# A change to a kernel

A Trainium2 kernel in raw Bass. Each change is traced through the code before it is run; then its result is given, and at the end why.

## The inputs

From the reference program:

~~~python
kernel_name = 'mk_perceiver_d1_seqx_r8_eab2a7'
~~~

The reference program's inputs, by name, type and shape:

~~~text
x: float32 [1, 128, 512]
ctx_4096: float32 [1, 2048, 512]
L0_attn_w_qkv: float32 [6144, 512]
L0_attn_w_dense: float32 [512, 4096]
L0_ffn_W_gate: float16 [1792, 512]
L0_ffn_W_up: float16 [1792, 512]
L0_ffn_W_down: float16 [512, 1792]
~~~

## The kernel

This version passes the check below.

~~~python
from contextlib import ExitStack
import concourse.bass as bass
from concourse import mybir
ALU = mybir.AluOpType
ACT = mybir.ActivationFunctionType
AX_X = mybir.AxisListType.X
F32 = mybir.dt.float32
F32R = mybir.dt.float32r
F16 = mybir.dt.float16
BF16 = mybir.dt.bfloat16
U32 = mybir.dt.uint32
P = 128
TB = 4
RAW_SLOTS = 6
EARLY_SLOTS = 3
AHEAD = 4
WT_SLOTS = 12
TP_BANKS = 3
TURN_SLOTS = 3
TURN_LEAD = 5
LOW_SHARE = 3
ATT_SLOTS = 4
LAST_P, LAST_V = 3, 1
LEAD = 3
EPS = 1e-5
MASKED = -1e30
def plan_blocks(n_ctx, n_kv, n_q):
    blocks = [("ctx", i) for i in range(n_ctx)]
    others = [(kind, i) for i in range(n_kv) for kind in "kv"]
    assert len(others) == AHEAD
    for g in range(AHEAD):
        blocks += [others[g], ("q", g)]
    for g in range(AHEAD, n_q):
        blocks += [("dense", g - AHEAD), ("q", g)]
    return blocks + [("dense", g) for g in range(n_q - AHEAD, n_q)]
def perceiver_layer_kernel(nc: bass.Bass, x, ctx_in, w_qkv, w_dense, w_gate, w_up, w_down, out):
    _, S, D = x.shape
    SK = ctx_in.shape[1]
    HD = w_dense.shape[1]
    M = w_gate.shape[0]
    DH = 128
    KVD = (w_qkv.shape[0] - HD) // 2
    KVH = KVD // DH
    G = HD // KVD
    BW = TB * P
    assert S == P and D == BW and G == TB and SK % BW == 0 and M % (4 * 64) == 0
    SCALE = float(DH) ** -0.5
    NCTX, NKV, NQ = SK // BW, KVD // BW, HD // BW
    BLOCKS = plan_blocks(NCTX, NKV, NQ)
    NB = len(BLOCKS)
    EARLY_BLOCKS = RAW_SLOTS + EARLY_SLOTS
    NU = NB * TB
    last_unit = {k: b * TB + TB - 1 for b, k in enumerate(BLOCKS)}
    by_dve = [BLOCKS[u // TB][0] in "kvq" for u in range(NU)]
    nth = [sum(by_dve[:u]) if by_dve[u] else u - sum(by_dve[:u]) for u in range(NU)]
    tp_units = [u for u in range(NU) if not by_dve[u]]
    turned_units = [u for u in range(NU) if by_dve[u]]
    by_pool = [by_dve[u] and not (u < last_unit["dense", 0] and nth[u] % LOW_SHARE == 0) for u in range(NU)]
    nth_lo = [sum(by_pool[:u]) if by_pool[u] else u - sum(by_pool[:u]) for u in range(NU)]
    PC_IN = D // 4 // 64
    PC_DN = M // 4 // 64
    JG, JD = M // 32, D // 32
    NF = -(-PC_DN // 2)
    with ExitStack() as ctx:
        def sb(name, shape, dt=F32):
            return ctx.enter_context(nc.sbuf_tensor(name, shape, dt))
        def sem(name):
            return ctx.enter_context(nc.semaphore(name))
        raw = sb("raw", [P, RAW_SLOTS, TB, BW])
        wt_hi = sb("wt_hi", [P, WT_SLOTS, BW], F32R)
        wt_lo = sb("wt_lo", [P, WT_SLOTS, BW], F32R)
        ffn_wt = sb("ffn_wt", [P, 3, M * 2])
        turned = sb("turned", [P, TURN_SLOTS, BW])
        x_sb = sb("x_sb", [P, D])
        x1_sb = sb("x1_sb", [P, D])
        xn_sb = sb("xn_sb", [P, D])
        xT_hi = sb("xT_hi", [P, TB, P], F32R)
        xT_lo = sb("xT_lo", [P, TB, P], F32R)
        kT = sb("kT", [P, KVH, P])
        v_hi = sb("v_hi", [P, KVH, P], F32R)
        v_lo = sb("v_lo", [P, KVH, P], F32R)
        qk_sb = sb("qk_sb", [P, BW])
        qT = sb("qT", [P, G * P])
        p_sb = sb("p_sb", [P, G, P])
        pT_hi = sb("pT_hi", [P, G * P], F32R)
        pT_lo = sb("pT_lo", [P, G * P], F32R)
        aT_hi = sb("aT_hi", [P, ATT_SLOTS, G, P], F32R)
        aT_lo = sb("aT_lo", [P, ATT_SLOTS, G, P], F32R)
        ident = sb("ident", [P, P])
        ident_b = sb("ident_b", [P, P], BF16)
        mask = sb("mask", [P, G, P], BF16)
        stats = sb("stats", [P, 3, 6])
        mv = sb("mv", [P, 3, 2])
        rstd = sb("rstd", [P, 3])
        var_eps = sb("var_eps", [P, 3])
        minus_half = sb("minus_half", [P, 1])
        x_max = sb("x_max", [P, NCTX])
        x_negmax = sb("x_negmax", [P, 2])
        x_sum = sb("x_sum", [P, NCTX])
        x_tot = sb("x_tot", [P, 2])
        s_max = sb("s_max", [P, NQ, G])
        s_negmax = sb("s_negmax", [P, NQ, G])
        s_sum = sb("s_sum", [P, NQ, G])
        s_inv = sb("s_inv", [P, NQ, G])
        flat = ffn_wt[:].rearrange("p a b -> p (a b)")
        xp_sb = flat[:, 0:SK].rearrange("p (b n) -> p b n", b=NCTX)
        xpT_sb = flat[:, SK:2 * SK].rearrange("p (b n) -> p b n", b=NCTX)
        early = flat[:, 2 * SK:2 * SK + EARLY_SLOTS * TB * BW].rearrange("p (s t n) -> p s t n", s=EARLY_SLOTS, t=TB)
        def raw_slot(b):
            if b < EARLY_BLOCKS:
                return b, (raw[:, b] if b < RAW_SLOTS else early[:, b - RAW_SLOTS]), None
            s = (b - EARLY_BLOCKS) % RAW_SLOTS
            return s, raw[:, s], (b - EARLY_BLOCKS if b < EARLY_BLOCKS + RAW_SLOTS else b - RAW_SLOTS)
        def raw_count(b):
            before = raw_slot(b)[2]
            parts = 4 if by_dve[TB * b] else 0 if b == 0 else 1
            return 16 * parts + (0 if before is None else raw_count(before))
        GROW = M * 2
        area = raw[:].rearrange("p s t n -> p (s t n)")
        down_at = ((NB - 6 - EARLY_BLOCKS) % RAW_SLOTS) * TB * BW
        down_raw = area[:, down_at:down_at + GROW]
        x2_sb, out_sb = area[:, 0:D], area[:, D:2 * D]
        x3T_hi, x3T_lo = (area[:, n * D:n * D + D // 2].bitcast(F16).rearrange("p (c t) -> p c t", c=TB)
                          for n in (2, 3))
        silu_sb = [area[:, (4 + f) * D:(5 + f) * D] for f in range(NF)]
        h_sb = [area[:, (8 + f) * D:(9 + f) * D] for f in range(NF)]
        assert 12 * D <= down_at and 2 * PC_DN + 2 * NF <= 2 * WT_SLOTS and 2 * NF <= WT_SLOTS
        down_w = [wt_hi[:, k] if k < WT_SLOTS else wt_lo[:, 2 * NF + k - WT_SLOTS] for k in range(2 * PC_DN)]
        hT_hi, hT_lo = wt_lo[:, 0:NF], wt_lo[:, NF:2 * NF]
        bank = [ctx.enter_context(nc.psum_tensor(f"bank{i}", [P, BW], F32)) for i in range(8)]
        tp = bank[0:TP_BANKS]
        x_scores = bank[3:3 + NCTX]
        x_out = bank[7]
        scores, xpose, att_out, dense = bank[4:8]
        def proj_bank(n):
            return dense if n % 2 == 0 and n < 2 * NKV + AHEAD else bank[3]
        raw_landed = [sem(f"raw_landed{i}") for i in range(EARLY_BLOCKS)]
        ctx0_landed = [sem(f"ctx0_landed{c}") for c in range(TB)]
        x_landed = sem("x_landed")
        ffn_landed = [sem(f"ffn_landed{i}") for i in range(3)]
        out_stored = sem("out_stored")
        consts_ready = sem("consts_ready")
        unit_transposed = sem("unit_transposed")
        unit_turned = sem("unit_turned")
        hi_ready = sem("hi_ready")
        lo_ready = sem("lo_ready")
        turned_lo_ready = sem("turned_lo_ready")
        unit_used = sem("unit_used")
        var_ready = sem("var_ready")
        rstd_ready = sem("rstd_ready")
        norm_ready = sem("norm_ready")
        xpose_ready = sem("xpose_ready")
        normT_hi_ready = sem("normT_hi_ready")
        normT_lo_ready = sem("normT_lo_ready")
        qkT_ready = sem("qkT_ready")
        x_negmax_ready = sem("x_negmax_ready")
        x_exp_ready = sem("x_exp_ready")
        x_pT_ready = sem("x_pT_ready")
        x_pT_copied = sem("x_pT_copied")
        x_pv_done = sem("x_pv_done")
        qk_copied = sem("qk_copied")
        v_hi_ready = sem("v_hi_ready")
        v_lo_ready = sem("v_lo_ready")
        scored = sem("scored")
        negmax_ready = sem("negmax_ready")
        exp_ready = sem("exp_ready")
        inv_ready = sem("inv_ready")
        probs_ready = sem("probs_ready")
        pT_ready = sem("pT_ready")
        pT_hi_ready = sem("pT_hi_ready")
        pT_lo_ready = sem("pT_lo_ready")
        att_ready = sem("att_ready")
        aT_hi_ready = sem("aT_hi_ready")
        aT_lo_ready = sem("aT_lo_ready")
        dve_done = sem("dve_done")
        ffn_wt_ready = [sem(f"ffn_wt_ready{i}") for i in range(3)]
        gate_ready = sem("gate_ready")
        up_ready = sem("up_ready")
        silu_ready = sem("silu_ready")
        h_ready = sem("h_ready")
        hT_ready = sem("hT_ready")
        hT_hi_ready = sem("hT_hi_ready")
        down_w_ready = sem("down_w_ready")
        hT_lo_ready = sem("hT_lo_ready")
        down_done = sem("down_done")
        result_ready = sem("result_ready")
        def block_src(kind, i):
            if kind == "dense":
                return w_dense[:, i * BW:(i + 1) * BW].rearrange("(t p) n -> p t n", p=P)
            return ctx_in[0][i * BW:(i + 1) * BW].rearrange("(t p) n -> p t n", p=P)
        def wait_lo(eng, u):
            eng.wait_ge(turned_lo_ready if by_pool[u] else lo_ready, nth_lo[u] + 1)
        def quadrant_src(kind, i, q):
            rows = {"q": w_qkv[0:HD], "k": w_qkv[HD:HD + KVD], "v": w_qkv[HD + KVD:]}[kind]
            return rows[i * BW:(i + 1) * BW, q * P:(q + 1) * P].rearrange("(j b) d -> b j d", b=32)
        def wait_block_used(eng, b):
            if by_dve[TB * b]:
                eng.wait_ge(unit_turned, nth[TB * b + TB - 1] + 1)
            else:
                eng.wait_ge(unit_transposed, nth[TB * b + TB - 1] + 1)
        ffn_raw = [ffn_wt[:, 1, :], ffn_wt[:, 2, :], down_raw]
        ffn_dram = [w_gate, w_up, w_down]
        ffn_pc = [PC_IN, PC_IN, PC_DN]
        ffn_j = [JG, JG, JD]
        ffn_step_j = [512 // (32 * pc) for pc in ffn_pc]
        ffn_ops = [j // s for j, s in zip(ffn_j, ffn_step_j)]
        def ffn_view(w, part):
            return ffn_wt[:, w, :].bitcast(F16).rearrange("p (c n h) -> p c n h", c=ffn_pc[w], h=2)[part]
        PROJ = [k for k in BLOCKS if k[0] in "kvq"]
        QK = [k for k in PROJ if k[0] != "v"]
        COPY, XPOSE, SCORE, INVERSE, PROBS, VALUES = range(6)
        when = {}
        for k in PROJ:
            when[k, COPY], when[k, XPOSE] = last_unit[k] + 1, last_unit[k] + 2
            if k[0] == "q":
                before = ("q", k[1] - 1)
                if k[1] > 0:
                    when[k, XPOSE] = max(when[k, XPOSE], when[before, SCORE] + 1)
                    when[k, COPY] = max(when[k, COPY], when[before, XPOSE] + 1)
                when[k, SCORE] = when[k, XPOSE] + 3
                if k[1] > 0:
                    when[k, SCORE] = max(when[k, SCORE], when[before, PROBS])
                when[k, INVERSE] = when[k, SCORE] + 3
                due_by = last_unit["dense", k[1]] - TB + 1
                when[k, PROBS] = min(when[k, SCORE] + 7, due_by - LAST_P)
                when[k, VALUES] = min(when[k, PROBS] + 3, due_by - LAST_V)
        X_AHEAD = NCTX * TB + TURN_SLOTS
        PV_AHEAD = NCTX * TB + WT_SLOTS
        STEPS = range(NCTX * TB, NU)
        N_LN = 2
        def due(step, stage):
            return [k for k in PROJ if when.get((k, stage)) == step]
        ffn_at = {TB * (NB - 9) + n: (0, n) for n in range(ffn_ops[0])}
        ffn_at |= {TB * (NB - 6) + n: (1, n) for n in range(ffn_ops[1])}
        ffn_at |= {TB * NB - ffn_ops[2] + n: (2, n) for n in range(ffn_ops[2])}
        FFN_AT = EARLY_BLOCKS + RAW_SLOTS
        groups = [min(2, PC_DN - 2 * f) for f in range(NF)]
        gate_bank = [bank[i] for i in (0, 2, 4, 0)]
        up_bank = [bank[i] for i in (1, 3, 6, 1)]
        hT_bank = [bank[i] for i in (5, 2, 5, 2)]
        block = ctx.enter_context(nc.Block())
        @block.sync
        def _(sp):
            sp.dma_start(x_sb[:], x[0]).then_inc(x_landed, 16)
            def load_ffn(w, i):
                pc = ffn_pc[w]
                dst = ffn_raw[w].bitcast(F16).rearrange("p (j d) -> p j d", j=ffn_j[w])
                src = ffn_dram[w][:, i * pc * 64:(i + 1) * pc * 64].rearrange("(j b) d -> b j d", b=32)
                sp.dma_start(dst[32 * i:32 * i + 32], src).then_inc(ffn_landed[w], 16)
            for b, (kind, i) in enumerate(BLOCKS):
                slot, dst, old = raw_slot(b)
                if old is not None and BLOCKS[old][0] == "ctx":
                    sp.wait_ge(x_pv_done, old + 1)
                elif old is not None:
                    wait_block_used(sp, old)
                if 0 <= b - FFN_AT < 8:
                    load_ffn(*divmod(b - FFN_AT, 4))
                if b == NB - 1:
                    for past in (NB - 6, NB - 5):
                        wait_block_used(sp, past)
                    for q in range(4):
                        load_ffn(2, q)
                if by_dve[TB * b]:
                    for q in (0, 2, 1, 3):
                        part = dst[32 * q:32 * q + 32].rearrange("p t n -> p (t n)").rearrange("p (j d) -> p j d", d=P)
                        sp.dma_start(part, quadrant_src(kind, i, q)).then_inc(raw_landed[slot], 16)
                    continue
                src = block_src(kind, i)
                if b == 0:
                    for c in range(TB):
                        s = slice(c * P, (c + 1) * P)
                        sp.dma_start(dst[:, :, s], src[:, :, s]).then_inc(ctx0_landed[c], 16)
                else:
                    sp.dma_start(dst, src).then_inc(raw_landed[slot], 16)
            sp.wait_ge(result_ready, 1)
            sp.dma_start(out[0], out_sb).then_inc(out_stored, 16)
            sp.wait_ge(out_stored, 16)
        CONSTS = 7
        @block.gpsimd
        def _(pool):
            def inverse_root(k):
                pool.wait_ge(var_ready, k + 1)
                nc.gpsimd.tensor_tensor(rstd[:, k:k + 1], var_eps[:, k:k + 1], minus_half[:],
                                        ALU.pow).then_inc(rstd_ready, 1)
            nc.gpsimd.memset(minus_half[:], -0.5).then_inc(consts_ready, 1)
            nc.gpsimd.memset(ident[:], 0.0).then_inc(consts_ready, 1)
            nc.gpsimd.memset(ident_b[:], 0.0).then_inc(consts_ready, 1)
            nc.gpsimd.memset(mask[:], 0.0).then_inc(consts_ready, 1)
            pool.wait_ge(consts_ready, 4)
            for m in (ident, ident_b):
                nc.gpsimd.affine_select(out=m[:], in_=m[:], compare_op=ALU.not_equal, fill=1.0, base=0,
                                        pattern=[[-1, P]], channel_multiplier=1).then_inc(consts_ready, 1)
            nc.gpsimd.affine_select(out=mask[:], in_=mask[:], compare_op=ALU.is_ge, fill=MASKED, base=0,
                                    pattern=[[0, G], [-1, P]], channel_multiplier=1).then_inc(consts_ready, 1)
            done = [0]
            def lows_to(n):
                for u in range(done[0], min(n, NU)):
                    if by_pool[u]:
                        pool.wait_ge(hi_ready, u + 1)
                        nc.gpsimd.tensor_tensor(wt_lo[:, u % WT_SLOTS, :], turned[:, nth[u] % TURN_SLOTS, :],
                                                wt_hi[:, u % WT_SLOTS, :].bitcast(F32),
                                                ALU.subtract).then_inc(turned_lo_ready, 1)
                done[0] = max(done[0], min(n, NU))
            inverse_root(0)
            lows_to(PV_AHEAD)
            inverse_root(1)
            for step in STEPS:
                lows_to(step + LEAD + 1)
                for kind, g in due(step, INVERSE):
                    if kind != "q":
                        continue
                    pool.wait_ge(inv_ready, g + 1)
                    nc.gpsimd.tensor_tensor(p_sb[:], p_sb[:], s_inv[:, g, :].unsqueeze(2).to_broadcast([P, G, P]),
                                            ALU.mult).then_inc(probs_ready, 1)
            inverse_root(2)
        @block.tensor
        def _(pe):
            done = [0]
            def transposes_to(n):
                for u in range(done[0], min(n, NU)):
                    if by_dve[u]:
                        continue
                    b, c = divmod(u, TB)
                    slot, src, _ = raw_slot(b)
                    tp_bank = tp[nth[u] % TP_BANKS]
                    if b == 0:
                        pe.wait_ge(ctx0_landed[c], 16)
                    elif c == 0:
                        pe.wait_ge(raw_landed[slot], raw_count(b))
                    if nth[u] >= TP_BANKS:
                        wait_lo(pe, tp_units[nth[u] - TP_BANKS])
                    for t in range(TB):
                        last = nc.tensor.transpose(tp_bank[:, t * P:(t + 1) * P],
                                                   src[:, t, c * P:(c + 1) * P], ident[:])
                    last.then_inc(unit_transposed, 1)
                done[0] = max(done[0], min(n, NU))
            def transpose4(dst, tile_of, signal):
                for t in range(TB):
                    last = nc.tensor.transpose(dst[:, t * P:(t + 1) * P], tile_of(t), ident[:])
                last.then_inc(signal, 1)
            def left(n):
                kind, i = PROJ[n]
                if kind == "v":
                    pe.wait_ge(v_lo_ready, i + 1)
                else:
                    pe.wait_ge(qk_copied, QK.index(PROJ[n]) + 1)
            def product(u):
                b, c = divmod(u, TB)
                kind, i = BLOCKS[b]
                first, final = c == 0, c == TB - 1
                if kind == "dense":
                    hi, lo, dst = aT_hi[:, i % ATT_SLOTS, c, :], aT_lo[:, i % ATT_SLOTS, c, :], dense
                    first, final = first and i == 0, final and i == NQ - 1
                    if c == 0:
                        pe.wait_ge(aT_lo_ready, i + 1)
                    if first:
                        left(2 * NKV + AHEAD - 2)
                elif kind == "ctx":
                    hi, lo, dst = xT_hi[:, c, :], xT_lo[:, c, :], x_scores[i]
                    if u == 0:
                        pe.wait_ge(normT_lo_ready, 1)
                else:
                    n = PROJ.index((kind, i))
                    hi, lo, dst = xT_hi[:, c, :], xT_lo[:, c, :], proj_bank(n)
                    if c == 0 and n == 0:
                        pe.wait_ge(normT_lo_ready, 2)
                    elif c == 0 and n >= 2:
                        left(n - 1 if proj_bank(n) is proj_bank(n - 1) else n - 2)
                wait_lo(pe, u)
                w_hi, w_lo = wt_hi[:, u % WT_SLOTS, :], wt_lo[:, u % WT_SLOTS, :]
                nc.tensor.matmul(dst[:], hi, w_hi, start=first, stop=False)
                nc.tensor.matmul(dst[:], hi, w_lo, start=False, stop=False)
                nc.tensor.matmul(dst[:], lo, w_hi, start=False, stop=final).then_inc(unit_used, 1)
            pe.wait_ge(consts_ready, CONSTS)
            transposes_to(1)
            pe.wait_ge(norm_ready, 1)
            transpose4(bank[7], lambda t: xn_sb[:, t * P:(t + 1) * P], xpose_ready)
            for u in range(NCTX * TB):
                transposes_to(u + LEAD + 1)
                product(u)
            for b in range(NCTX):
                pe.wait_ge(x_exp_ready, b + 1)
                transpose4(x_scores[b], lambda t: xp_sb[:, b, t * P:(t + 1) * P], x_pT_ready)
            for b in range(NCTX):
                pe.wait_ge(x_pT_copied, b + 1)
                for t in range(TB):
                    mm = nc.tensor.matmul(x_out[:], xpT_sb[:, b, t * P:(t + 1) * P], raw[:, b, t, :],
                                          start=(b == 0 and t == 0), stop=(b == NCTX - 1 and t == TB - 1))
                mm.then_inc(x_pv_done, 1)
            pe.wait_ge(norm_ready, 2)
            transpose4(xpose, lambda t: xn_sb[:, t * P:(t + 1) * P], xpose_ready)
            transposed = {"qk": 0, "probs": 0}
            def xpose_left():
                if transposed["qk"] > 0:
                    pe.wait_ge(qkT_ready, transposed["qk"])
                if transposed["probs"] > 0:
                    pe.wait_ge(pT_lo_ready, transposed["probs"])
            def transpose_qk(j):
                pe.wait_ge(qk_copied, j + 1)
                xpose_left()
                transposed["qk"] += 1
                transpose4(xpose, lambda t: qk_sb[:, t * P:(t + 1) * P], xpose_ready)
            def score(g):
                pe.wait_ge(qkT_ready, QK.index(("q", g)) + 1)
                if g >= 1:
                    pe.wait_ge(exp_ready, G * g)
                nc.tensor.matmul(scores[:], ident_b[:], mask[:].rearrange("p g t -> p (g t)"),
                                 start=True, stop=False)
                for h in range(G):
                    s = slice(h * P, (h + 1) * P)
                    mm = nc.tensor.matmul(scores[:, s], qT[:, s], kT[:, g, :], start=False, stop=(h == G - 1))
                mm.then_inc(scored, 1)
            def transpose_probs(g):
                pe.wait_ge(probs_ready, g + 1)
                xpose_left()
                transposed["probs"] += 1
                transpose4(xpose, lambda t: p_sb[:, t, :], pT_ready)
            def values(g):
                pe.wait_ge(pT_lo_ready, g + 1)
                if g % TB == 0:
                    pe.wait_ge(v_lo_ready, g // TB + 1)
                if g >= 1:
                    pe.wait_ge(aT_lo_ready, g)
                nc.tensor.matmul(att_out[:], v_hi[:, g, :], pT_hi[:], start=True, stop=False)
                nc.tensor.matmul(att_out[:], v_hi[:, g, :], pT_lo[:], start=False, stop=False)
                nc.tensor.matmul(att_out[:], v_lo[:, g, :], pT_hi[:], start=False, stop=True).then_inc(att_ready, 1)
            for step in STEPS:
                transposes_to(step + LEAD + 1)
                for kind, i in due(step, XPOSE):
                    if kind != "v":
                        transpose_qk(QK.index((kind, i)))
                for kind, i in due(step, SCORE):
                    if kind == "q":
                        score(i)
                for kind, i in due(step, PROBS):
                    if kind == "q":
                        transpose_probs(i)
                for kind, i in due(step, VALUES):
                    if kind == "q":
                        values(i)
                product(step)
            pe.wait_ge(norm_ready, 3)
            xpose_left()
            transpose4(xpose, lambda t: xn_sb[:, t * P:(t + 1) * P], xpose_ready)
            def gate_up(f):
                n = 64 * groups[f]
                if f == 0:
                    pe.wait_ge(normT_lo_ready, 3)
                    for w in range(2):
                        pe.wait_ge(ffn_wt_ready[w], ffn_ops[w])
                if f == NF - 1:
                    pe.wait_ge(h_ready, 1)
                for w, dst, signal in ((0, gate_bank[f], gate_ready), (1, up_bank[f], up_ready)):
                    view = ffn_wt[:, w, :].bitcast(F16).rearrange("p (c i m h) -> p c i m h", c=PC_IN, i=4, h=2)
                    for c in range(TB):
                        mv_w = view[:, c // 2, :, 128 * f:128 * f + n, c % 2]
                        o = dst[:, 0:4 * n].rearrange("p (i m) -> p i m", i=4)
                        nc.tensor.matmul(o, x3T_hi[:, c, :], mv_w, start=(c == 0), stop=False)
                        mm = nc.tensor.matmul(o, x3T_lo[:, c, :], mv_w, start=False, stop=(c == TB - 1))
                    mm.then_inc(signal, 1)
            def transpose_h(f):
                pe.wait_ge(h_ready, f + 1)
                if f >= 2:
                    pe.wait_ge(hT_lo_ready, f - 1)
                for t in range(2 * groups[f]):
                    last = nc.tensor.transpose(hT_bank[f][:, t * P:(t + 1) * P], h_sb[f][:, t * P:(t + 1) * P], ident[:])
                last.then_inc(hT_ready, 1)
            def down(f):
                pe.wait_ge(hT_lo_ready, f + 1)
                for t in range(2 * groups[f]):
                    k = 4 * f + t
                    pe.wait_ge(down_w_ready, k + 1)
                    nc.tensor.matmul(x_out[:], hT_hi[:, f, t * P:(t + 1) * P], down_w[k], start=(k == 0), stop=False)
                    mm = nc.tensor.matmul(x_out[:], hT_lo[:, f, t * P:(t + 1) * P], down_w[k], start=False,
                                          stop=(k == 2 * PC_DN - 1))
                if f == NF - 1:
                    mm.then_inc(down_done, 1)
            for f in range(NF + 2):
                if f < NF:
                    gate_up(f)
                if 1 <= f <= NF:
                    transpose_h(f - 1)
                if f >= 2:
                    down(f - 2)
        @block.scalar
        def _(act):
            done = [0]
            def highs_to(n):
                for u in range(done[0], min(n, NU)):
                    if by_dve[u]:
                        act.wait_ge(unit_turned, nth[u] + 1)
                        src = turned[:, nth[u] % TURN_SLOTS, :]
                    else:
                        act.wait_ge(unit_transposed, nth[u] + 1)
                        src = tp[nth[u] % TP_BANKS][:]
                    if u >= WT_SLOTS:
                        act.wait_ge(unit_used, u - WT_SLOTS + 1)
                    nc.scalar.activation(wt_hi[:, u % WT_SLOTS, :], src, ACT.Copy).then_inc(hi_ready, 1)
                done[0] = max(done[0], min(n, NU))
            highs_to(1)
            act.wait_ge(xpose_ready, 1)
            nc.scalar.activation(xT_hi[:].rearrange("p c t -> p (c t)"), bank[7][:], ACT.Copy).then_inc(normT_hi_ready, 1)
            for u in range(NCTX * TB):
                highs_to(u + LEAD + 1)
            highs_to(X_AHEAD)
            act.wait_ge(x_negmax_ready, 1)
            for b in range(NCTX):
                nc.scalar.activation(xp_sb[:, b, :], x_scores[b][:], ACT.Exp, bias=x_negmax[:, 0:1],
                                     accum_out=x_sum[:, b:b + 1]).then_inc(x_exp_ready, 1)
            highs_to(PV_AHEAD)
            act.wait_ge(xpose_ready, 2)
            nc.scalar.activation(xT_hi[:].rearrange("p c t -> p (c t)"), xpose[:], ACT.Copy).then_inc(normT_hi_ready, 1)
            for step in STEPS:
                highs_to(step + LEAD + 1)
                for kind, i in due(step, COPY):
                    act.wait_ge(unit_used, last_unit[kind, i] + 1)
                    src = proj_bank(PROJ.index((kind, i)))
                    if kind == "v":
                        nc.scalar.activation(v_hi[:, TB * i:TB * i + TB, :].rearrange("p h e -> p (h e)"), src[:],
                                             ACT.Copy).then_inc(v_hi_ready, 1)
                    else:
                        j = QK.index((kind, i))
                        act.wait_ge(xpose_ready, N_LN + j)
                        nc.scalar.activation(qk_sb[:], src[:], ACT.Copy).then_inc(qk_copied, 1)
                for kind, i in due(step, XPOSE):
                    if kind == "v":
                        continue
                    act.wait_ge(xpose_ready, N_LN + QK.index((kind, i)) + 1)
                    if kind == "k":
                        dst = kT[:, TB * i:TB * i + TB, :].rearrange("p h t -> p (h t)")
                    else:
                        dst = qT[:]
                        if i >= 1:
                            act.wait_ge(scored, i)
                    nc.scalar.activation(dst, xpose[:], ACT.Copy).then_inc(qkT_ready, 1)
                for kind, i in due(step, SCORE):
                    if kind != "q":
                        continue
                    act.wait_ge(negmax_ready, i + 1)
                    if i >= 1:
                        act.wait_ge(pT_ready, i)
                    for h in range(G):
                        nc.scalar.activation(p_sb[:, h, :], scores[:, h * P:(h + 1) * P], ACT.Exp,
                                             bias=s_negmax[:, i, h:h + 1], scale=SCALE,
                                             accum_out=s_sum[:, i, h:h + 1]).then_inc(exp_ready, 1)
                for kind, i in due(step, PROBS):
                    if kind != "q":
                        continue
                    act.wait_ge(pT_ready, i + 1)
                    if i >= 1:
                        act.wait_ge(att_ready, i)
                    nc.scalar.activation(pT_hi[:], xpose[:], ACT.Copy).then_inc(pT_hi_ready, 1)
                for kind, i in due(step, VALUES):
                    if kind != "q":
                        continue
                    act.wait_ge(att_ready, i + 1)
                    if i >= ATT_SLOTS:
                        act.wait_ge(unit_used, last_unit["dense", i - ATT_SLOTS] + 1)
                    nc.scalar.activation(aT_hi[:, i % ATT_SLOTS].rearrange("p h t -> p (h t)"), att_out[:],
                                         ACT.Copy).then_inc(aT_hi_ready, 1)
            act.wait_ge(xpose_ready, N_LN + len(QK) + 1)
            act.wait_ge(unit_transposed, nth[NU - 1] + 1)
            nc.scalar.activation(x3T_hi.rearrange("p c t -> p (c t)"), xpose[:], ACT.Copy).then_inc(normT_hi_ready, 1)
            act.wait_ge(ffn_wt_ready[2], ffn_ops[2])
            view = ffn_wt[:, 2, :].bitcast(F16).rearrange("p (c n h) -> p c h n", c=PC_DN, h=2)
            def down_weights(k0, k1):
                for k in range(k0, min(k1, 2 * PC_DN)):
                    nc.scalar.activation(down_w[k], view[:, k // 2, k % 2, :], ACT.Copy).then_inc(down_w_ready, 1)
            down_weights(0, 7)
            for f in range(NF + 1):
                if f < NF:
                    n = 256 * groups[f]
                    act.wait_ge(gate_ready, f + 1)
                    nc.scalar.activation(silu_sb[f][:, 0:n], gate_bank[f][:, 0:n], ACT.Silu).then_inc(silu_ready, 1)
                if f >= 1:
                    n = 256 * groups[f - 1]
                    act.wait_ge(hT_ready, f)
                    nc.scalar.activation(hT_hi[:, f - 1, 0:n], hT_bank[f - 1][:, 0:n], ACT.Copy).then_inc(hT_hi_ready, 1)
                down_weights(7 + 3 * f, 10 + 3 * f)
        @block.vector
        def _(dve):
            chain = [0]
            def link(ins):
                chain[0] += 1
                ins.then_inc(dve_done, 1)
                dve.wait_ge(dve_done, chain[0])
            done = [0]
            turns_done = [0]
            def turns_to(n):
                for u in range(turns_done[0], min(n, NU)):
                    if not by_dve[u]:
                        continue
                    b, c = divmod(u, TB)
                    slot, src, _ = raw_slot(b)
                    if c == 0:
                        dve.wait_ge(raw_landed[slot], raw_count(b))
                    if nth[u] >= TURN_SLOTS:
                        wait_lo(dve, turned_units[nth[u] - TURN_SLOTS])
                    part = src.rearrange("p t n -> p (t n)").rearrange("p (j d) -> p j d", d=P)[:, :, 32 * c:32 * c + 32]
                    nc.vector.transpose(turned[:, nth[u] % TURN_SLOTS, :].rearrange("p (j b) -> p j b", b=32),
                                        part).then_inc(unit_turned, 1)
                turns_done[0] = max(turns_done[0], min(n, NU))
            def lows_to(n):
                for u in range(done[0], min(n, NU)):
                    if by_pool[u]:
                        continue
                    dve.wait_ge(hi_ready, u + 1)
                    src = turned[:, nth[u] % TURN_SLOTS, :] if by_dve[u] else tp[nth[u] % TP_BANKS][:]
                    nc.vector.tensor_tensor(wt_lo[:, u % WT_SLOTS, :], src,
                                            wt_hi[:, u % WT_SLOTS, :].bitcast(F32), ALU.subtract).then_inc(lo_ready, 1)
                done[0] = max(done[0], min(n, NU))
            def paired(v, c):
                return v.rearrange("p (i c a h) -> p c h i a", i=4, c=c, h=2)
            def chunked(v, c):
                return v.rearrange("p (c h i a) -> p c h i a", c=c, h=2, i=4)
            def norm(k, src):
                link(nc.vector.bn_stats(stats[:, k, :], src))
                link(nc.vector.bn_aggr(mv[:, k, :], stats[:, k, :]))
                nc.vector.tensor_scalar(var_eps[:, k:k + 1], mv[:, k, 1:2], EPS, None, ALU.add).then_inc(var_ready, 1)
                dve.wait_ge(rstd_ready, k + 1)
                parts = [(xn_sb[:], src)]
                if k == 1:
                    parts = [(xn_sb[:].rearrange("p (c i a) -> p c i a", c=TB, i=4),
                              src.rearrange("p (i c a) -> p c i a", i=4, c=TB))]
                if k == 2:
                    parts = [(chunked(xn_sb[:], PC_IN)[:, c], paired(src, PC_IN)[:, c]) for c in range(PC_IN)]
                for dst, part in parts:
                    last = nc.vector.tensor_scalar(dst, part, mv[:, k, 0:1], rstd[:, k:k + 1], ALU.subtract, ALU.mult)
                last.then_inc(norm_ready, 1)
            def ffn_transpose(w, n):
                if n == 0:
                    dve.wait_ge(ffn_landed[w], 64)
                    if w >= 1:
                        dve.wait_ge(ffn_wt_ready[w - 1], ffn_ops[w - 1])
                j0, j1 = n * ffn_step_j[w], (n + 1) * ffn_step_j[w]
                pc = ffn_pc[w]
                src = ffn_raw[w].bitcast(U32)[:, j0 * pc * 32:j1 * pc * 32]
                dst = ffn_wt[:, w, :].bitcast(U32).rearrange("p (c j b) -> p j c b", c=pc, b=32)[:, j0:j1]
                nc.vector.transpose(dst, src.rearrange("p (j c a) -> p j c a", c=pc, a=32)).then_inc(ffn_wt_ready[w], 1)
            dve.wait_ge(x_landed, 16)
            norm(0, x_sb[:])
            lows_to(1)
            dve.wait_ge(normT_hi_ready, 1)
            nc.vector.tensor_tensor(xT_lo[:].rearrange("p c t -> p (c t)"), bank[7][:],
                                    xT_hi[:].rearrange("p c t -> p (c t)").bitcast(F32),
                                    ALU.subtract).then_inc(normT_lo_ready, 1)
            for u in range(NCTX * TB):
                lows_to(u + LEAD + 1)
                if u == NCTX * TB - TB:
                    turns_to(X_AHEAD)
                if u % TB == TB - 1:
                    b = u // TB
                    dve.wait_ge(unit_used, u + 1)
                    nc.vector.tensor_reduce(x_max[:, b:b + 1], x_scores[b][:], AX_X, ALU.max).then_inc(dve_done, 1)
                    chain[0] += 1
            dve.wait_ge(dve_done, chain[0])
            link(nc.vector.tensor_reduce(x_negmax[:, 1:2], x_max[:], AX_X, ALU.max))
            nc.vector.tensor_scalar(x_negmax[:, 0:1], x_negmax[:, 1:2], -1.0, None, ALU.mult).then_inc(x_negmax_ready, 1)
            for b in range(NCTX):
                dve.wait_ge(x_pT_ready, b + 1)
                nc.vector.tensor_copy(xpT_sb[:, b, :], x_scores[b][:]).then_inc(x_pT_copied, 1)
            link(nc.vector.tensor_reduce(x_tot[:, 0:1], x_sum[:], AX_X, ALU.add))
            link(nc.vector.reciprocal(x_tot[:, 1:2], x_tot[:, 0:1]))
            for u in range(X_AHEAD, PV_AHEAD):
                turns_to(u + 1)
                lows_to(u - TURN_SLOTS + 2)
            lows_to(PV_AHEAD)
            dve.wait_ge(x_pv_done, NCTX)
            link(nc.vector.scalar_tensor_tensor(out=x1_sb[:], in0=x_out[:], scalar=x_tot[:, 1:2], in1=x_sb[:],
                                                op0=ALU.mult, op1=ALU.add))
            norm(1, x1_sb[:])
            dve.wait_ge(normT_hi_ready, 2)
            nc.vector.tensor_tensor(xT_lo[:].rearrange("p c t -> p (c t)"), xpose[:],
                                    xT_hi[:].rearrange("p c t -> p (c t)").bitcast(F32),
                                    ALU.subtract).then_inc(normT_lo_ready, 1)
            for step in STEPS:
                turns_to(step + TURN_LEAD + 1)
                lows_to(step + LEAD + 1)
                for kind, i in due(step, COPY):
                    if kind == "v":
                        dve.wait_ge(v_hi_ready, i + 1)
                        s = slice(TB * i, TB * i + TB)
                        nc.vector.tensor_tensor(v_lo[:, s, :].rearrange("p h e -> p (h e)"),
                                                proj_bank(PROJ.index((kind, i)))[:],
                                                v_hi[:, s, :].rearrange("p h e -> p (h e)").bitcast(F32),
                                                ALU.subtract).then_inc(v_lo_ready, 1)
                for kind, i in due(step, SCORE):
                    if kind != "q":
                        continue
                    dve.wait_ge(scored, i + 1)
                    link(nc.vector.tensor_reduce(s_max[:, i, :], scores[:].rearrange("p (g t) -> p g t", g=G),
                                                 AX_X, ALU.max))
                    nc.vector.tensor_scalar(s_negmax[:, i, :], s_max[:, i, :], -SCALE, None,
                                            ALU.mult).then_inc(negmax_ready, 1)
                if step in ffn_at:
                    ffn_transpose(*ffn_at[step])
                for kind, i in due(step, INVERSE):
                    if kind != "q":
                        continue
                    dve.wait_ge(exp_ready, G * (i + 1))
                    nc.vector.reciprocal(s_inv[:, i, :], s_sum[:, i, :]).then_inc(inv_ready, 1)
                for kind, i in due(step, PROBS):
                    if kind != "q":
                        continue
                    dve.wait_ge(pT_hi_ready, i + 1)
                    nc.vector.tensor_tensor(pT_lo[:], xpose[:], pT_hi[:].bitcast(F32), ALU.subtract)\
                        .then_inc(pT_lo_ready, 1)
                for kind, i in due(step, VALUES):
                    if kind != "q":
                        continue
                    dve.wait_ge(aT_hi_ready, i + 1)
                    nc.vector.tensor_tensor(aT_lo[:, i % ATT_SLOTS].rearrange("p h t -> p (h t)"), att_out[:],
                                            aT_hi[:, i % ATT_SLOTS].rearrange("p h t -> p (h t)").bitcast(F32),
                                            ALU.subtract).then_inc(aT_lo_ready, 1)
            dve.wait_ge(unit_used, NU)
            link(nc.vector.tensor_tensor(x2_sb, dense[:], x1_sb[:], ALU.add))
            norm(2, x2_sb)
            dve.wait_ge(normT_hi_ready, 3)
            nc.vector.tensor_tensor(x3T_lo.rearrange("p c t -> p (c t)"), xpose[:],
                                    x3T_hi.rearrange("p c t -> p (c t)"), ALU.subtract).then_inc(normT_lo_ready, 1)
            for f in range(NF + 1):
                if f < NF:
                    n = 256 * groups[f]
                    dve.wait_ge(silu_ready, f + 1)
                    dve.wait_ge(up_ready, f + 1)
                    c = groups[f]
                    for k in range(c):
                        last = nc.vector.tensor_tensor(chunked(h_sb[f][:, 0:n], c)[:, k],
                                                       paired(up_bank[f][:, 0:n], c)[:, k],
                                                       paired(silu_sb[f][:, 0:n], c)[:, k], ALU.mult)
                    last.then_inc(h_ready, 1)
                if f >= 1:
                    n = 256 * groups[f - 1]
                    dve.wait_ge(hT_hi_ready, f)
                    nc.vector.tensor_tensor(hT_lo[:, f - 1, 0:n], hT_bank[f - 1][:, 0:n],
                                            hT_hi[:, f - 1, 0:n].bitcast(F32), ALU.subtract).then_inc(hT_lo_ready, 1)
            dve.wait_ge(down_done, 1)
            nc.vector.tensor_tensor(out_sb, x_out[:], x2_sb, ALU.add).then_inc(result_ready, 1)
_INS = ["x", "ctx_4096", "L0_attn_w_qkv", "L0_attn_w_dense", "L0_ffn_W_gate", "L0_ffn_W_up", "L0_ffn_W_down"]
def kernel(**inputs):
    import numpy as np
    import concourse.bacc as bacc
    from concourse.bass_utils import run_bass_kernel_spmd
    nc = bacc.Bacc("TRN2", target_bir_lowering=False, num_devices=1)
    arrays, args = {}, []
    for name in _INS:
        a = np.ascontiguousarray(inputs[name])
        arrays[f"in_{name}"] = a
        args.append(nc.dram_tensor(f"in_{name}", a.shape, mybir.dt.from_np(a.dtype), kind="ExternalInput").ap())
    out = nc.dram_tensor("out", inputs["x"].shape, F32, kind="ExternalOutput").ap()
    perceiver_layer_kernel(nc, *args, out)
    r = run_bass_kernel_spmd(nc, [arrays], core_ids=[0])
    return r.results[0]["out"]
~~~

## The check

Each version is built for the chip and then run in the instruction-level simulator with its race detector on. The run must end, and the outputs must be finite and agree with the reference within bounds. A version can fail by a data race, a semaphore race, a deadlock, NaN or inf, wrong values, a read of memory that it has not written, or a refusal by the build. The simulator fills memory that was never written with NaN and refuses most reads of bytes that still belong to an earlier tile.

## Change 1, to the kernel above

~~~diff
--- before.py
+++ after.py
@@ -16,8 +16,8 @@
 AHEAD = 4
 WT_SLOTS = 12
 TP_BANKS = 3
-TURN_SLOTS = 3
-TURN_LEAD = 5
+TURN_SLOTS = 4
+TURN_LEAD, HIGH_LEAD, LOW_LEAD = 8, 7, 6
 LOW_SHARE = 3
 ATT_SLOTS = 4
 LAST_P, LAST_V = 3, 1
@@ -55,8 +55,8 @@
     nth = [sum(by_dve[:u]) if by_dve[u] else u - sum(by_dve[:u]) for u in range(NU)]
     tp_units = [u for u in range(NU) if not by_dve[u]]
     turned_units = [u for u in range(NU) if by_dve[u]]
-    by_pool = [by_dve[u] and not (u < last_unit["dense", 0] and nth[u] % LOW_SHARE == 0) for u in range(NU)]
-    nth_lo = [sum(by_pool[:u]) if by_pool[u] else u - sum(by_pool[:u]) for u in range(NU)]
+    shared = [by_dve[u] and u < last_unit["dense", 0] and nth[u] % LOW_SHARE == 0 for u in range(NU)]
+    nth_low = [sum(shared[:u]) if shared[u] else nth[u] - by_dve[u] * sum(shared[:u]) for u in range(NU)]
     PC_IN = D // 4 // 64
     PC_DN = M // 4 // 64
     JG, JD = M // 32, D // 32
@@ -143,6 +143,8 @@
         unit_transposed = sem("unit_transposed")
         unit_turned = sem("unit_turned")
         hi_ready = sem("hi_ready")
+        turned_hi_ready = sem("turned_hi_ready")
+        shared_lo_ready = sem("shared_lo_ready")
         lo_ready = sem("lo_ready")
         turned_lo_ready = sem("turned_lo_ready")
         unit_used = sem("unit_used")
@@ -189,7 +191,8 @@
                 return w_dense[:, i * BW:(i + 1) * BW].rearrange("(t p) n -> p t n", p=P)
             return ctx_in[0][i * BW:(i + 1) * BW].rearrange("(t p) n -> p t n", p=P)
         def wait_lo(eng, u):
-            eng.wait_ge(turned_lo_ready if by_pool[u] else lo_ready, nth_lo[u] + 1)
+            signal = shared_lo_ready if shared[u] else turned_lo_ready if by_dve[u] else lo_ready
+            eng.wait_ge(signal, nth_low[u] + 1)
         def quadrant_src(kind, i, q):
             rows = {"q": w_qkv[0:HD], "k": w_qkv[HD:HD + KVD], "v": w_qkv[HD + KVD:]}[kind]
             return rows[i * BW:(i + 1) * BW, q * P:(q + 1) * P].rearrange("(j b) d -> b j d", b=32)
@@ -295,8 +298,8 @@
             done = [0]
             def lows_to(n):
                 for u in range(done[0], min(n, NU)):
-                    if by_pool[u]:
-                        pool.wait_ge(hi_ready, u + 1)
+                    if by_dve[u] and not shared[u]:
+                        pool.wait_ge(turned_hi_ready, nth[u] + 1)
                         nc.gpsimd.tensor_tensor(wt_lo[:, u % WT_SLOTS, :], turned[:, nth[u] % TURN_SLOTS, :],
                                                 wt_hi[:, u % WT_SLOTS, :].bitcast(F32),
                                                 ALU.subtract).then_inc(turned_lo_ready, 1)
@@ -305,7 +308,7 @@
             lows_to(PV_AHEAD)
             inverse_root(1)
             for step in STEPS:
-                lows_to(step + LEAD + 1)
+                lows_to(step + LOW_LEAD + 1)
                 for kind, g in due(step, INVERSE):
                     if kind != "q":
                         continue
@@ -485,33 +488,39 @@
         @block.scalar
         def _(act):
             done = [0]
+            def high(u, src, signal):
+                if u >= WT_SLOTS:
+                    act.wait_ge(unit_used, u - WT_SLOTS + 1)
+                nc.scalar.activation(wt_hi[:, u % WT_SLOTS, :], src, ACT.Copy).then_inc(signal, 1)
             def highs_to(n):
                 for u in range(done[0], min(n, NU)):
+                    if not by_dve[u]:
+                        act.wait_ge(unit_transposed, nth[u] + 1)
+                        high(u, tp[nth[u] % TP_BANKS][:], hi_ready)
+                done[0] = max(done[0], min(n, NU))
+            turns_done = [0]
+            def turned_highs_to(n):
+                for u in range(turns_done[0], min(n, NU)):
                     if by_dve[u]:
                         act.wait_ge(unit_turned, nth[u] + 1)
-                        src = turned[:, nth[u] % TURN_SLOTS, :]
-                    else:
-                        act.wait_ge(unit_transposed, nth[u] + 1)
-                        src = tp[nth[u] % TP_BANKS][:]
-                    if u >= WT_SLOTS:
-                        act.wait_ge(unit_used, u - WT_SLOTS + 1)
-                    nc.scalar.activation(wt_hi[:, u % WT_SLOTS, :], src, ACT.Copy).then_inc(hi_ready, 1)
-                done[0] = max(done[0], min(n, NU))
+                        high(u, turned[:, nth[u] % TURN_SLOTS, :], turned_hi_ready)
+                turns_done[0] = max(turns_done[0], min(n, NU))
             highs_to(1)
             act.wait_ge(xpose_ready, 1)
             nc.scalar.activation(xT_hi[:].rearrange("p c t -> p (c t)"), bank[7][:], ACT.Copy).then_inc(normT_hi_ready, 1)
             for u in range(NCTX * TB):
                 highs_to(u + LEAD + 1)
-            highs_to(X_AHEAD)
+            turned_highs_to(X_AHEAD)
             act.wait_ge(x_negmax_ready, 1)
             for b in range(NCTX):
                 nc.scalar.activation(xp_sb[:, b, :], x_scores[b][:], ACT.Exp, bias=x_negmax[:, 0:1],
                                      accum_out=x_sum[:, b:b + 1]).then_inc(x_exp_ready, 1)
-            highs_to(PV_AHEAD)
+            turned_highs_to(PV_AHEAD)
             act.wait_ge(xpose_ready, 2)
             nc.scalar.activation(xT_hi[:].rearrange("p c t -> p (c t)"), xpose[:], ACT.Copy).then_inc(normT_hi_ready, 1)
             for step in STEPS:
                 highs_to(step + LEAD + 1)
+                turned_highs_to(step + HIGH_LEAD + 1)
                 for kind, i in due(step, COPY):
                     act.wait_ge(unit_used, last_unit[kind, i] + 1)
                     src = proj_bank(PROJ.index((kind, i)))
@@ -600,15 +609,22 @@
                     nc.vector.transpose(turned[:, nth[u] % TURN_SLOTS, :].rearrange("p (j b) -> p j b", b=32),
                                         part).then_inc(unit_turned, 1)
                 turns_done[0] = max(turns_done[0], min(n, NU))
+            def low(u, src):
+                nc.vector.tensor_tensor(wt_lo[:, u % WT_SLOTS, :], src, wt_hi[:, u % WT_SLOTS, :].bitcast(F32),
+                                        ALU.subtract).then_inc(shared_lo_ready if by_dve[u] else lo_ready, 1)
             def lows_to(n):
                 for u in range(done[0], min(n, NU)):
-                    if by_pool[u]:
-                        continue
-                    dve.wait_ge(hi_ready, u + 1)
-                    src = turned[:, nth[u] % TURN_SLOTS, :] if by_dve[u] else tp[nth[u] % TP_BANKS][:]
-                    nc.vector.tensor_tensor(wt_lo[:, u % WT_SLOTS, :], src,
-                                            wt_hi[:, u % WT_SLOTS, :].bitcast(F32), ALU.subtract).then_inc(lo_ready, 1)
+                    if not by_dve[u]:
+                        dve.wait_ge(hi_ready, nth[u] + 1)
+                        low(u, tp[nth[u] % TP_BANKS][:])
                 done[0] = max(done[0], min(n, NU))
+            shared_done = [0]
+            def shared_lows_to(n):
+                for u in range(shared_done[0], min(n, NU)):
+                    if shared[u]:
+                        dve.wait_ge(turned_hi_ready, nth[u] + 1)
+                        low(u, turned[:, nth[u] % TURN_SLOTS, :])
+                shared_done[0] = max(shared_done[0], min(n, NU))
             def paired(v, c):
                 return v.rearrange("p (i c a h) -> p c h i a", i=4, c=c, h=2)
             def chunked(v, c):
@@ -663,8 +679,8 @@
             link(nc.vector.reciprocal(x_tot[:, 1:2], x_tot[:, 0:1]))
             for u in range(X_AHEAD, PV_AHEAD):
                 turns_to(u + 1)
-                lows_to(u - TURN_SLOTS + 2)
-            lows_to(PV_AHEAD)
+                shared_lows_to(u - TURN_SLOTS + 2)
+            shared_lows_to(PV_AHEAD)
             dve.wait_ge(x_pv_done, NCTX)
             link(nc.vector.scalar_tensor_tensor(out=x1_sb[:], in0=x_out[:], scalar=x_tot[:, 1:2], in1=x_sb[:],
                                                 op0=ALU.mult, op1=ALU.add))
@@ -676,6 +692,7 @@
             for step in STEPS:
                 turns_to(step + TURN_LEAD + 1)
                 lows_to(step + LEAD + 1)
+                shared_lows_to(step + LOW_LEAD + 1)
                 for kind, i in due(step, COPY):
                     if kind == "v":
                         dve.wait_ge(v_hi_ready, i + 1)
~~~

### Trace

1. The hunks, in order.
 - Constants: `TURN_SLOTS` goes from 3 to 4; `TURN_LEAD, HIGH_LEAD, LOW_LEAD = 8, 7, 6`. This touches `turned`, `X_AHEAD` and the slot index `nth[u] % TURN_SLOTS`.
 - `by_pool`/`nth_lo` become `shared`/`nth_low`.
 - New semaphores `turned_hi_ready` and `shared_lo_ready`.
 - `wait_lo` chooses among three semaphores.
 - Pool `lows_to` waits on `turned_hi_ready`; its step loop uses `LOW_LEAD`.
 - ACT: `highs_to` is split into `highs_to` (PE-transposed units) and `turned_highs_to` (DVE-turned units).
 - DVE: `lows_to` is narrowed to non-turned units, with a new `shared_lows_to` for the shared ones. The loop after the context phase calls `shared_lows_to(u - TURN_SLOTS + 2)`, and the step loop adds `shared_lows_to(step + LOW_LEAD + 1)`.

2. Sizes. `assert len(others) == AHEAD` gives NKV = 2, so KVD = 1024, HD = 4096 and NQ = 8. The four score banks are `bank[3:3+NCTX]`, with `x_out = bank[7]`, so NCTX is at most 4. NB = NCTX + 20, and `12 * D <= down_at` requires (NCTX + 5) % 6 to be at least 3, which leaves NCTX = 4. So NB = 24 and NU = 96. Units 0..15 are ctx; 16..47 are k, q, v and q blocks, all turned, with nth = u - 16. From block 12 (unit 48) to block 19, dense and q blocks alternate; blocks 20 to 23 are dense.

3. Space. `turned` grows by 2048 bytes per partition. M is a multiple of 256; the `early` area needs 6M >= 10240, and 2·PC_DN + 2·NF <= 24, so M is 1792 or 2048. With M = 2048, the bytes are: raw 49152, wt 49152, ffn_wt 49152, turned 8192, x/x1/xn 6144, xT 4096, kT 4096, v 8192, qk/qT/p 6144, pT 4096, aT 16384, ident/ident_b/mask 1792, and small tiles about 700. The sum is about 207300, below the usable space of about 208 KiB that the Trainium skill gives. Two more semaphores also fit. Nothing refuses here.

4. Do the new counters match their increments? `shared[u]` holds for turned u < `last_unit["dense", 0]` = 51 with nth % 3 == 0, so units 16, 19, 22, ..., 46. `nth_low` is 0 for unit 16 and 1 for unit 19. For Pool unit 17, it is 1 - 1 = 0; for unit 18, 2 - 1 = 1; for unit 20, 4 - 2 = 2. Pool's first increments are for units 17, 18, 20, so the counts agree. For ctx units `by_dve * sum` is 0 and the count is nth. Each of the three semaphores has one producing engine. `hi_ready` is now incremented only for non-turned units and awaited as `nth[u] + 1`; `turned_hi_ready` likewise for turned units. The counts close.

5. Are the weight slots safe when ACT runs turned highs ahead of ordinary ones? `high` waits `unit_used >= u - WT_SLOTS + 1`, and `product` increments once per unit in order after its third matmul. With lead 7, the furthest wait at step s is unit s - 5, already consumed in the earlier PE steps. The low writes the same slot only after its high's signal. That closes.

6. DVE before the step loop, run by hand. At ctx loop u = 12, `turns_to(X_AHEAD)` is `turns_to(20)`: units 16, 17, 18, 19 with nth 0..3. None has `nth[u] >= TURN_SLOTS`, so no slot wait occurs. All four slots of `turned` are now full.

7. Which lows exist by the end of the ctx loop? Its calls are `lows_to(u + LEAD + 1)`, up to `lows_to(19)`. The old body covered units 16..18 whenever `by_pool` was false, so shared unit 16 was subtracted there. The new body begins `if not by_dve[u]:`, so units 16..18 are passed over. The ctx loop has no `shared_lows_to` call, nor do the max, negmax, `x_pT_copied` or reciprocal lines after it. `shared_lo_ready` therefore stands at 0.

8. The next loop is `for u in range(X_AHEAD, PV_AHEAD)`, that is 20..27. Its first trip calls `turns_to(21)`, which handles unit 20. Here nth = 4 and `nth[u] >= TURN_SLOTS` is true, so `wait_lo(dve, turned_units[0])` runs. Unit 16 is shared, so the instruction is `dve.wait_ge(shared_lo_ready, 1)`.

9. Can anything meet that wait? Only `low` increments `shared_lo_ready`, and only in the DVE stream. The first such call is `shared_lows_to(u - TURN_SLOTS + 2)` = `shared_lows_to(18)`, on the line after `turns_to(u + 1)` in the same trip. DVE runs its own stream in order, and the Trainium skill calls its queue strict FIFO, so the subtraction for unit 16 sits behind the wait that needs it. The wait can never be met.

10. Was the old code saved by a line rather than by luck? There X_AHEAD was 19, and the first trip turned unit 19, waiting on unit 16's low. Step 7's `lows_to(19)` had already issued that low, so the old wait could pass. Splitting the function removed exactly this producer.

11. What follows on other engines? DVE never turns unit 20, so ACT's `turned_highs_to(PV_AHEAD)` stops at unit 20 on `unit_turned >= 5`. Pool completes lows 17 and 18, then waits at unit 20 for `turned_hi_ready >= 5`. PE can finish the value products, then waits on `norm_ready >= 2`, which DVE would raise later. SP cannot reach `result_ready`. Nothing outside DVE touches `shared_lo_ready`.

12. Remaining places, briefly. In later trips turn u needs the low of u - 4, and trip u - 1 calls `shared_lows_to(u - 3)`, which covers it; only the first trip is uncovered. In the step loop, turn s + 8 needs unit s + 4 during the contiguous run, and the preceding step covered shared units through s + 5. That part closes.

13. Could something fail before DVE stops? In the ctx phase, turned units are written by DVE, read by ACT after `unit_turned`, and read by Pool after `turned_hi_ready`; no turned slot is rewritten before unit 20. The ctx lows wait on `hi_ready` by nth, which equals u there. No race appears earlier.

14. Forecast: the self-wait in steps 8 and 9 is certain on every schedule, since consumer and sole producer sit in the wrong order on one queue. The run should stop in a deadlock, with DVE waiting for `shared_lo_ready` to reach 1.

Verdict before the run: it deadlocks (chance of passing: 2 in 100).

### Result

The version deadlocked.

~~~text
DeadlockException: Deadlock detected!
simulate(): machine quiescent with 31 timeline(s) still parked — deadlock:
  core 0 I-103: parked on SemWait { wait: SyncWait { sync_type: semaphore, id: 120, ant_name: Some("unit_turned"), wait_mode: sem_ge_imm, wait_value: Some(8), wait_reg: None }, receive_overhead_ns: 0 }
  core 0 I-1386: parked on SemWait { wait: SyncWait { sync_type: semaphore, id: 120, ant_name: Some("unit_turned"), wait_mode: sem_ge_imm, wait_value: Some(5), wait_reg: None }, receive_overhead_ns: 4 }
  core 0 I-171: parked on SemWait { wait: SyncWait { sync_type: semaphore, id: 122, ant_name: Some("turned_hi_ready"), wait_mode: sem_ge_imm, wait_value: Some(5), wait_reg: None }, receive_overhead_ns: 35 }
  core 0 I-1875: parked on SemWait { wait: SyncWait { sync_type: semaphore, id: 123, ant_name: Some("shared_lo_ready"), wait_mode: sem_ge_imm, wait_value: Some(1), wait_reg: None }, receive_overhead_ns: 7 }
[cut]
~~~

## Trying a fix

Steps 7 to 9 found it: I-1875 waits for `shared_lo_ready` at 1, DVE's wait before turning unit 20. I-1386 and I-171, each parked at 5, are step 11's followers. The repair must issue each trip's shared low before that trip's turn.

~~~diff
--- before.py
+++ after.py
@@ -679,6 +679,6 @@
             link(nc.vector.reciprocal(x_tot[:, 1:2], x_tot[:, 0:1]))
             for u in range(X_AHEAD, PV_AHEAD):
+                shared_lows_to(u - TURN_SLOTS + 1)
                 turns_to(u + 1)
-                shared_lows_to(u - TURN_SLOTS + 2)
             shared_lows_to(PV_AHEAD)
             dve.wait_ge(x_pv_done, NCTX)
~~~

Trip 20 now issues the low of unit 16 before turning unit 20. Its high needs only `unit_turned` at 1 and `unit_used` at 5, both supplied in the context phase. Each later trip covers unit u - 4 likewise, and `shared_lows_to(PV_AHEAD)` finishes unit 25. No space or count changes. The remaining risk is a second fault in the step loop, whose longer leads have not yet run; the slot waits there appear to close. Chance of passing: 90 in 100.

The patched version passed the check.

The pass confirms that no wait in the patched order is left unmet and that no later fault shows under the longer leads; the patched version was not run on a chip. The patch cures the fault. It gives up no part of the change: the other shared lows keep their places between the turns, and only the low of unit 16 moves ahead of the turn of unit 20. Only the first trip needed the move: a call that issues the low of unit 16 just before this loop, with the loop left as it was, would meet the same wait.

## Why change 1 failed

The rule comes from the code: a stream cannot pass a wait whose only increment it issues later. Before the change, `lows_to(u + LEAD + 1)` in the context loop reached turned units as well, and so issued unit 16's low ahead of the first slot reuse. A chip would hang too (not run), since the Trainium skill gives VectorE a strict FIFO queue.

The trace in hindsight. The forecast was right. Steps 7 to 9 decided it, and step 11 foresaw the waits of ACT and Pool. One statement in step 11 is false: "Nothing outside DVE touches `shared_lo_ready`". PE also waits on it, through `wait_lo(pe, u)` in `product` for shared units; only its increments are confined to DVE, which is what the argument needs. The patched version's pass agrees with the space, count and weight-slot findings of steps 3 to 5, and with the later trips and the step loop in step 12.

To carry over. When one in-order helper is split by kind, list every earlier call of the old helper and check that each wait in the same stream whose increments only that stream issues still has them issued before it, starting with the first slot reuse.
